# A change to a kernel

A Trainium2 kernel in Tile. Each change is traced through the code before it is run; then its result is given, and at the end why.

## The inputs

From the reference program:

~~~python
kernel_name = 'mk_hybrid_d1_jaxref_r4_5baa11'
~~~

The reference program's inputs, by name, type and shape:

~~~text
L0_attn_a_x: float32 [1, 4096, 256]
L0_attn_a_Wi: float32 [256, 256]
L0_attn_a_bi: float32 [256]
L0_attn_a_Wf: float32 [256, 256]
L0_attn_a_bf: float32 [256]
L0_attn_a_Wo: float32 [256, 256]
L0_attn_a_bo: float32 [256]
L0_attn_a_Ws: float32 [256, 256]
L0_attn_a_bs: float32 [256]
L0_attn_a_gamma: float32 [256]
L0_attn_a_beta: float32 [256]
L0_attn_b_Wq: float32 [256, 256]
L0_attn_b_bq: float32 [256]
L0_attn_b_Wk: float32 [256, 256]
L0_attn_b_bk: float32 [256]
L0_attn_b_Wv: float32 [256, 256]
L0_attn_b_bv: float32 [256]
L0_attn_b_Wo: float32 [256, 256]
L0_attn_b_bo: float32 [256]
L0_ffn_W_r: float32 [256, 256]
L0_ffn_W_k: float32 [256, 256]
L0_ffn_W_v: float32 [256, 256]
L0_ffn_mu_r: float32 [256]
L0_ffn_mu_k: float32 [256]
~~~

## The kernel

This version passes the check below.

~~~python
from contextlib import ExitStack
import numpy as np
import concourse.bass as bass
import concourse.tile as tile
from concourse import mybir
from concourse.masks import make_identity
from concourse._compat import with_exitstack
F32 = mybir.dt.float32
F32R = mybir.dt.float32r
BF16 = mybir.dt.bfloat16
AF = mybir.ActivationFunctionType
ALU = mybir.AluOpType
AX = mybir.AxisListType
PSUM = bass.MemoryType.PSUM
DRAM = bass.MemoryType.DRAM
P = 128
T = 4096
D = 256
NB = 8
QB = 512
HB = 256
HD = 16
NG = 4
EPS = 1e-5
NEG = -3e38
RINGS = 6, 8
SETS = 2, 3
EARLY = 3
PACE = 40, 60, 200
FIRST = [0, 1], [2, 3], [4, 5, 6]
PRESET = 30
LAG = 8
MARGIN = 12
VW = 16 * (HD + 1) + 15
@with_exitstack
def hybrid_kernel(ctx: ExitStack, tc: tile.TileContext, x, w_s4, w_ffn, w_att, cvec, rvec, out):
    nc = tc.nc
    consts = ctx.enter_context(tc.tile_pool(name="consts", bufs=1))
    dram = ctx.enter_context(tc.tile_pool(name="dram", bufs=1, space=DRAM))
    small = ctx.enter_context(tc.tile_pool(name="small", bufs=2))
    att = ctx.enter_context(tc.tile_pool(name="att", bufs=1))
    psum = ctx.enter_context(tc.tile_pool(name="psum", bufs=1, space=PSUM))
    BI, BF, BO, BS, MUR, MUK, BQ, BK = range(8)
    GAM, BET, BV, BOA = range(4)
    WI, WF, WO, WS = range(4)
    WR, WK, WV = range(3)
    AQ, AK, AV, AO = range(4)
    nh = QB // HB * NB
    nj = HB // P
    kd = [dram.tile([8, 2, 48, QB], F32, name=f"kd{b}") for b in range(NB)]
    qd = [dram.tile([8, 2, 48, QB], F32, name=f"qd{b}") for b in range(NB)]
    vd = [dram.tile([P, 4, VW], F32, name=f"vd{b}") for b in range(NB)]
    x2d = [dram.tile([P, nj, D], F32, name=f"x2d{h}") for h in range(nh)]
    od = [dram.tile([P, 4, D], F32, name=f"od{b}") for b in range(NB)]
    turns = {"st": FIRST[0], "mx": FIRST[1], "o": [7], "dense": [5, 6, 0, 3, 1, 4, 2]}
    taken = dict.fromkeys(turns, 0)
    def bank(who, shape, name):
        i = turns[who][taken[who] % len(turns[who])]
        taken[who] += 1
        return psum.tile(shape, F32, tag=f"b{i}", name=name)
    def set_turns(who, banks):
        turns[who], taken[who] = banks, 0
    ident = consts.tile([P, P], F32, name="ident")
    make_identity(nc, ident)
    cv = consts.tile([P, 8, 2], F32, name="cv")
    nc.scalar.dma_start(cv, cvec)
    rv = consts.tile([P, 4, D], F32, name="rv")
    hb = consts.tile([P, 3, 2], F32, name="hb")
    nc.vector.tensor_scalar(hb, cv[:, 0:3, :], 0.5, None, ALU.mult)
    omu = consts.tile([P, 2, 2], F32, name="omu")
    nc.vector.tensor_scalar(omu, cv[:, MUR:MUK + 1, :], -1.0, 1.0, ALU.mult, ALU.add)
    mhalf = consts.tile([P, 4], F32, name="mhalf")
    nc.gpsimd.memset(mhalf, -0.5)
    carry = [consts.tile([P, 2, 1], F32, name=f"carry{i}") for i in range(2)]
    for t in carry:
        nc.gpsimd.memset(t, 0.0)
    ident_bf = consts.tile([P, P], BF16, name="ident_bf")
    nc.vector.tensor_copy(ident_bf, ident)
    mask_bf = consts.tile([P, P], BF16, name="mask_bf")
    nc.gpsimd.memset(mask_bf, 0.0)
    nc.gpsimd.affine_select(mask_bf, mask_bf, [[-1, P]], ALU.is_ge, NEG, base=0, channel_multiplier=1)
    class Dense:
        def __init__(self, work, bufs, who):
            self.work, self.bufs, self.who = work, bufs, who
        def tile(self, shape, tag, name, dtype=F32):
            return self.work.tile(shape, dtype, tag=tag, bufs=self.bufs.get(tag, 1), name=name)
        def parts(self, tag, n):
            return self.tile([P, 2, 2, HB], tag, f"{tag}_{n}", F32R)
        def copy(self, dst, src):
            if state["max"] == len(units) - 1:
                nc.vector.tensor_copy(dst, src)
            else:
                nc.scalar.copy(dst, src)
        def split_weights(self, pool, src, name, eng, raw="u"):
            hi = pool.tile([P, 2, D], F32R, name=f"{name}_hi")
            lo = pool.tile([P, 2, D], F32R, name=f"{name}_lo")
            raw = self.tile([P, 2, D], raw, f"{name}_raw")
            eng.dma_start(raw, src)
            nc.scalar.copy(hi, raw)
            nc.vector.tensor_tensor(lo, raw, hi.bitcast(F32), ALU.subtract)
            return hi, lo
        def normalise(self, dst, src, n):
            mv = small.tile([P, nj, 2], F32, tag=f"mv{n[0]}", name=f"mv_{n}")
            for j in range(nj):
                st = small.tile([P, 6], F32, tag=f"st{n[0]}", name=f"st_{n}_{j}")
                nc.vector.bn_stats(st, src[:, j])
                nc.vector.bn_aggr(mv[:, j], st)
            rs = small.tile([P, nj], F32, tag=f"rs{n[0]}", name=f"rs_{n}")
            nc.gpsimd.tensor_scalar(rs, mv[:, :, 1], EPS, None, ALU.add)
            nc.gpsimd.tensor_tensor(rs, rs, mhalf[:, 0:nj], ALU.pow)
            nm = small.tile([P, nj], F32, tag=f"nm{n[0]}", name=f"nm_{n}")
            nc.vector.scalar_tensor_tensor(nm, mv[:, :, 0], -1.0, rs, ALU.mult, ALU.mult)
            for j in range(nj):
                if state["max"] == len(units) - 1:
                    nc.vector.tensor_scalar(dst[:, j], src[:, j], rs[:, j:j + 1], nm[:, j:j + 1], ALU.mult, ALU.add)
                else:
                    nc.scalar.activation(dst[:, j], src[:, j], AF.Identity, bias=nm[:, j:j + 1], scale=rs[:, j:j + 1])
        def turn(self, src, n):
            ps = bank(self.who, [P, 2, HB], f"tp_{n}")
            for c in range(2):
                for j in range(nj):
                    nc.tensor.transpose(ps[:, c, j * P:(j + 1) * P], src[:, j, c * P:(c + 1) * P], ident)
            return ps
        def split(self, t, src, eng):
            self.copy(t[:, 0], src)
            eng.tensor_tensor(t[:, 1], src, t[:, 0].bitcast(F32), ALU.subtract)
        def turn_split(self, src, tag, n):
            t = self.parts(tag, n)
            self.split(t, self.turn(src, n), nc.vector)
            return t
        def project(self, w, t, n):
            ps = bank(self.who, [P, 2, HB], f"pj_{n}")
            terms = [(a, b, c) for c in range(2) for a, b in ((0, 0), (1, 0), (0, 1))]
            for e in range(2):
                for i, (a, b, c) in enumerate(terms):
                    nc.tensor.matmul(ps[:, e], w[a][:, c, e * P:(e + 1) * P], t[:, b, c], start=(i == 0), stop=(i == 5))
            return ps
        def project_tok(self, t, w, n):
            ps = bank(self.who, [P, nj, D], f"pt_{n}")
            terms = [(a, b, c) for c in range(2) for a, b in ((0, 0), (1, 0), (0, 1))]
            for j in range(nj):
                for k, (a, b, c) in enumerate(terms):
                    nc.tensor.matmul(ps[:, j], t[:, b, c, j * P:(j + 1) * P], w[a][:, c], start=(k == 0), stop=(k == 5))
            return ps
        def ffn(self, dst, src, which, w, n):
            u = self.tile([P, nj, D], "u", f"fu_{n}")
            self.normalise(u, src, f"f{n}")
            ut = self.tile([P, 2, HB + 1], "fut", f"fut_{n}")
            nc.gpsimd.tensor_copy(ut[:, :, 0:1], carry[which])
            self.copy(ut[:, :, 1:HB + 1], self.turn(u, f"f{n}"))
            yield
            nc.gpsimd.tensor_copy(carry[which], ut[:, :, HB:HB + 1])
            mixed = {}
            for m in (1, 0):
                mx = self.tile([P, 2, HB], "mx", f"mx{m}_{n}")
                for c in range(2):
                    if state["max"] == len(units) - 1:
                        nc.vector.tensor_scalar(mx[:, c], ut[:, c, 0:HB], omu[:, m, c:c + 1], None, ALU.mult)
                    else:
                        nc.scalar.activation(mx[:, c], ut[:, c, 0:HB], AF.Copy, scale=omu[:, m, c:c + 1])
                    nc.vector.scalar_tensor_tensor(mx[:, c], ut[:, c, 1:HB + 1], cv[:, MUR + m, c:c + 1], mx[:, c],
                                                   ALU.mult, ALU.add)
                mixed[m] = self.parts(f"mix{m}", n)
                self.split(mixed[m], mx, nc.gpsimd)
            ps = self.project(w[WK], mixed[1], f"k{n}")
            k = self.tile([P, 2, HB], "k", f"k_{n}")
            nc.scalar.activation(k, ps, AF.Relu)
            nc.vector.tensor_tensor(k, k, k, ALU.mult)
            ka = self.parts("ka", n)
            self.split(ka, k, nc.vector)
            yield
            ps = self.project_tok(mixed[0], w[WR], f"r{n}")
            r = self.tile([P, nj, D], "r", f"r_{n}")
            nc.scalar.activation(r, ps, AF.Tanh, scale=0.5)
            yield
            ps = self.project_tok(ka, w[WV], f"v{n}")
            nc.vector.scalar_tensor_tensor(r, r, 1.0, ps, ALU.add, ALU.mult)
            nc.vector.scalar_tensor_tensor(dst, r, 0.5, src, ALU.mult, ALU.add)
    def in_periods(order, n):
        running = {}
        for k in range(n + max(d for _, d in order)):
            for stage, d in order:
                h = k - d
                if 0 <= h < n:
                    if (stage, h) not in running:
                        running[stage, h] = stage(h)
                    while next(running[stage, h], None) is False:
                        yield False
                    yield
    ring, sets = [], []
    def add_tiles(pool, nring, nsets):
        for _ in range(nsets):
            i = add_tiles.sets
            add_tiles.sets += 1
            qs = [pool.tile([P, QB], F32R, name=f"q{i}{h}") for h in range(4)]
            for t in qs:
                nc.gpsimd.memset(t.bitcast(F32), 0.0)
            sets.append(qs)
        for _ in range(nring):
            i = add_tiles.ring
            add_tiles.ring += 1
            kt = pool.tile([P, 2, QB], F32R, name=f"kr{i}")
            nc.gpsimd.memset(kt.bitcast(F32), 1.0)
            ring.append((kt, pool.tile([P, 4, 83], F32, name=f"vr{i}")))
    add_tiles.sets = add_tiles.ring = 0
    mst = [att.tile([P, 4, 32], F32, name=f"mst{i}") for i in range(2)]
    units = [(g, b) for b in range(min(EARLY, NB)) for g in range(NG)]
    units += [(g, b) for g in range(NG) for b in range(EARLY, NB)]
    kv, qset = {}, {}
    pieces = {"n": 0}
    ready = {}
    state = {"searched": 0, "loaded": 0, "max": -1, "main": -1, "credit": 0.0, "fill": 0.0, "ahead": False, "p": 0}
    last_pe = [None]
    later = []
    def in_turn(ins):
        if last_pe[0] is not None:
            tc.add_manual_dep(ins.ins, last_pe[0].ins.name, mybir.DependencyInfo(
                mybir.DependencyClass.NoSync, mybir.DependencyReason.DATA), reason="in_turn")
        last_pe[0] = ins
    def load_ahead():
        while state["loaded"] < len(units):
            g, b = units[state["loaded"]]
            missing = [c for c in range(b + 1) if (g, c) not in kv]
            if b not in ready or len(ring) < len(missing) or not sets:
                return
            for c in missing:
                kt, v = kv[g, c] = ring.pop(0)
                for half in range(2):
                    nc.sync.dma_start(kt[64 * half + 2:64 * half + 50].bitcast(F32),
                                      kd[c][2 * g:2 * g + 2, half].rearrange("a r t -> r a t"))
            qs = qset[g, b] = sets.pop(0)
            for h in range(4):
                r0 = 64 * (h % 2)
                nc.gpsimd.memset(qs[h][r0:r0 + 2].bitcast(F32), 0.0)
                nc.sync.dma_start(qs[h][r0 + 2:r0 + 50].bitcast(F32), qd[b][2 * g + h // 2, h % 2])
            for c in missing:
                nc.sync.dma_start(kv[g, c][1], vd[c][:, :, 68 * g:68 * g + 83])
            state["loaded"] += 1
    def unit_max(g, b):
        n = f"{g}{b}"
        qs = qset[g, b]
        mp = small.tile([P, 16, 8], F32, tag="mp", name=f"mp{n}")
        for h in range(4):
            for j in range(4):
                q = qs[h][:, j * P:(j + 1) * P]
                for c in range(b + 1):
                    ps = bank("mx", [P, QB], f"mx{n}_{h}_{j}_{c}")
                    keys = kv[g, c][0][:, h // 2]
                    w = QB
                    if c < b:
                        in_turn(nc.tensor.matmul(ps, q, keys, start=True, stop=True))
                    else:
                        w = (j + 1) * P
                        w2 = max(w, 256)
                        in_turn(nc.tensor.matmul(ps[:, 0:w2], q, keys[:, 0:w2], start=True, stop=False))
                        in_turn(nc.tensor.matmul(ps[:, w - P:w], ident_bf, mask_bf, start=False, stop=True))
                    nc.vector.tensor_reduce(mp[:, 4 * j + h, c:c + 1], ps[:, 0:w], AX.X, ALU.max)
                    yield
        m = small.tile([P, 4, 4], F32, tag="m", name=f"m{n}")
        nc.vector.tensor_reduce(m.rearrange("p a b -> p (a b)"), mp[:, :, 0:b + 1], AX.X, ALU.max)
        ms = mst[units.index((g, b)) % 2]
        hi = small.tile([P, 4, 4], F32R, tag="mhi", name=f"mhi{n}")
        nc.vector.tensor_scalar(hi, m, -1.0, None, ALU.mult)
        nc.vector.tensor_copy(ms[:, :, 0:8:2], hi.bitcast(F32))
        nc.vector.scalar_tensor_tensor(ms[:, :, 1:8:2], m, -1.0, hi.bitcast(F32), ALU.mult, ALU.subtract)
        def finish():
            pt = bank("mx", [P, QB], f"mt{n}")
            for j in range(4):
                in_turn(nc.tensor.transpose(pt[0:32, j * P:(j + 1) * P], ms[:, j], ident))
            mr = small.tile([8, QB], F32R, tag="mr", bufs=1, name=f"mr{n}")
            nc.scalar.copy(mr, pt[0:8])
            for h in range(4):
                r0 = 64 * (h % 2)
                nc.sync.dma_start(qs[h][r0:r0 + 2].bitcast(F32), mr[2 * h:2 * h + 2].bitcast(F32))
        later.append([6, (g, b), finish])
    def all_max():
        for i, (g, b) in enumerate(units):
            while state["loaded"] <= i or (not state["ahead"] and pieces["n"] < ready[b] + LAG):
                yield False
            for _ in unit_max(g, b):
                yield True
            state["max"] = i
    stream = all_max()
    def search(n):
        for _ in range(n):
            more = next(stream, False)
            state["searched"] += more
            if not more:
                return False
        return True
    def pass_time(upto=None):
        for item in list(later):
            item[0] -= 1
            if item[0] <= 0 or item[1] == upto:
                later.remove(item)
                item[2]()
    fillers = []
    front_pools, back_pools = ExitStack(), ExitStack()
    late = {}
    def widen():
        if not late:
            front_pools.close()
            late["more"] = back_pools.enter_context(tc.tile_pool(name="more", bufs=1, reuse_waits="tile"))
            late["back"] = back_pools.enter_context(tc.tile_pool(name="back", bufs=1, reuse_waits="tile"))
            add_tiles(late["more"], RINGS[1], SETS[1])
            state["ahead"] = True
            load_ahead()
    def fill(n):
        for _ in range(n):
            while fillers:
                try:
                    if next(fillers[0]) is not False:
                        pieces["n"] += 1
                    break
                except StopIteration:
                    fillers.pop(0)
            if not fillers:
                if len(turns["mx"]) < 4:
                    set_turns("mx", [3, 4, 5, 6])
                    set_turns("st", [0, 1, 2])
                    widen()
                return
            load_ahead()
    weights = [(att, f"p{i}") for i in range(3)]
    def unit_main(i, search_rate, fill_rate):
        g, b = units[i]
        n = f"{g}{b}"
        qs = qset[g, b]
        o = bank("o", [P, QB], f"o{n}")
        nk = 4 * b + 4
        pend = []
        batch = len(weights) // 2
        def values(i, kb, kj, q0, p):
            for h in range(4):
                in_turn(nc.tensor.matmul(o[32 * h:32 * h + 32, q0:], kv[g, kb][1][:, kj, 17 * h:17 * h + 32],
                                         p[:, h, q0:], start=(i == 0), stop=(i == nk - 1), tile_position=(0, 32 * h)))
        order = list(range(4 * b, nk)) + list(range(4 * b))
        for i, kt in enumerate(order):
            kb, kj = divmod(kt, 4)
            q0 = kj * P if kb == b else 0
            s0 = min(q0, 256)
            pool, tag = weights[state["p"] % len(weights)]
            state["p"] += 1
            p = pool.tile([P, 4, QB], F32, tag=tag, name=f"p{n}_{kt}")
            for h in range(4):
                st = bank("st", [P, QB], f"s{n}_{kt}_{h}")
                in_turn(nc.tensor.matmul(st[:, s0:], kv[g, kb][0][:, h // 2, kj * P:(kj + 1) * P], qs[h][:, s0:],
                                         start=True, stop=True))
                state["credit"] += search_rate(4 * i + h)
                k = int(state["credit"])
                state["credit"] -= k
                search(k)
                state["fill"] += fill_rate(4 * i + h)
                k = int(state["fill"])
                state["fill"] -= k
                fill(k)
                pass_time()
                nc.scalar.activation(p[:, h, q0:], st[:, q0:], AF.Exp, scale=0.25)
            if kb == b:
                nc.gpsimd.affine_select(p[:, :, q0:q0 + P], p[:, :, q0:q0 + P], [[0, 4], [1, P]], ALU.is_ge, 0.0,
                                        base=0, channel_multiplier=-1)
            pend.append((i, kb, kj, q0, p))
            if len(pend) >= 2 * batch:
                for args in pend[:batch]:
                    values(*args)
                del pend[:batch]
        for args in pend:
            values(*args)
        ot = att.tile([P, QB], F32, tag="ot", name=f"ot{n}")
        nc.scalar.copy(ot, o)
        def finish():
            pt = bank("mx", [P, 4, P], f"ott{n}")
            for j in range(4):
                in_turn(nc.tensor.transpose(pt[:, j], ot[:, j * P:(j + 1) * P], ident))
            ptv = pt.rearrange("p j (h w) -> p j h w", w=32)
            rc = small.tile([P, 4, 4], F32, tag="rc", name=f"rc{n}")
            nc.vector.reciprocal(rc, ptv[:, :, :, 16])
            if g == NG - 1 and b in whole:
                oa = whole[b][:, :, 64 * g:64 * g + 64]
            else:
                oa = att.tile([P, 4, 64], F32, tag="oa", bufs=2, name=f"oa{n}")
            nc.vector.tensor_tensor(oa.rearrange("p j (h w) -> p j h w", w=16), ptv[:, :, :, 0:16],
                                    rc.unsqueeze(3).to_broadcast([P, 4, 4, 16]), ALU.mult)
            if b not in whole:
                nc.sync.dma_start(od[b][:, :, 64 * g:64 * g + 64], oa)
            done[b] = done.get(b, 0) + 1
        later.append([6, ("o", g, b), finish])
        sets.append(qset.pop((g, b)))
        if b < EARLY or b == NB - 1:
            ring.extend(kv.pop((g, c)) for c in range(b + 1))
        load_ahead()
    whole = {}
    done = {}
    fr = front_pools.enter_context(tc.tile_pool(name="front", bufs=1, reuse_waits="tile"))
    de = Dense(fr, {"x": 4, "hl": 2, "u": 2, "su": 3, "ut": 2, "y": 2, "x1": 2, "x2": 2, "fut": 2}, "dense")
    ws4, wffn, watt = {}, {}, {}
    xs = {}
    def load_x(h):
        if h < nh:
            xs[h] = de.tile([P, nj, D], "x", f"x_{h}")
            nc.sync.dma_start(xs[h], x[h * HB:(h + 1) * HB].rearrange("(j p) d -> p j d", p=P))
    load_x(0)
    for i, nm, eng, raw in ((WS, "ws", nc.sync, "u"), (WI, "wi", nc.scalar, "u"), (WF, "wf", nc.sync, "x1"),
                            (WO, "wo", nc.scalar, "x1")):
        ws4[i] = de.split_weights(fr, w_s4[:, i], nm, eng, raw)
    nc.scalar.dma_start(rv, rvec.partition_broadcast(P))
    for h in (1, 2):
        load_x(h)
    for i, nm, raw in ((WK, "wk", "x2"), (WR, "wr", "x2"), (WV, "wv", "u")):
        wffn[i] = de.split_weights(consts, w_ffn[:, i], nm, nc.sync, raw)
    for i, nm, raw in ((AQ, "aq", "u"), (AK, "ak", "x2"), (AV, "av", "x2")):
        watt[i] = de.split_weights(fr, w_att[:, i], nm, nc.sync, raw)
    vstage = fr.tile([P, nj, VW], F32, name="vstage")
    nc.gpsimd.memset(vstage, 1.0)
    hlast = [None]
    x1s, x2s = {}, {}
    us, uts, ys = {}, {}, {}
    def enter(h):
        u = us[h] = de.tile([P, nj, D], "su", f"u_{h}")
        de.normalise(u, xs[h], f"a{h}")
        nc.gpsimd.tensor_tensor(xs[h], xs[h], rv[:, BET:BET + 1].to_broadcast([P, nj, D]), ALU.add)
        uts[h] = de.turn_split(u, "ut", f"a{h}")
        load_x(h + 3)
        yield
    def recur(h):
        ut = uts.pop(h)
        g = {}
        for i in (WS, WI, WF, WO):
            ps = de.project(ws4[i], ut, f"g{h}_{i}")
            g[i] = de.tile([P, 2, HB], "y" if i == WO else f"g{i}", f"g{i}_{h}")
            for e in range(2):
                if i == WS:
                    nc.scalar.activation(g[i][:, e], ps[:, e], AF.Tanh, bias=cv[:, BS, e:e + 1])
                else:
                    nc.scalar.activation(g[i][:, e], ps[:, e], AF.Tanh, bias=hb[:, i, e:e + 1], scale=0.5)
            if i == WI:
                nc.vector.scalar_tensor_tensor(g[WS], g[WI], 1.0, g[WS], ALU.add, ALU.mult)
            if i == WF:
                nc.gpsimd.tensor_scalar(g[WF], g[WF], 0.5, 0.5, ALU.mult, ALU.add)
                hs = de.tile([P, 2, HB], "h", f"h{h}")
                for e in range(2):
                    nc.vector.tensor_tensor_scan(hs[:, e], g[WF][:, e], g[WS][:, e],
                                                 0.0 if h == 0 else hlast[0][:, e], ALU.mult, ALU.add)
                hlast[0] = small.tile([P, 2, 1], F32, tag="hl", name=f"hl{h}")
                nc.gpsimd.tensor_copy(hlast[0], hs[:, :, HB - 1:HB])
            if i == WO:
                ys[h] = g[WO]
                nc.vector.scalar_tensor_tensor(ys[h], g[WO], 1.0, hs, ALU.add, ALU.mult)
            yield
    def leave(h):
        xt, u, y = xs.pop(h), us.pop(h), ys.pop(h)
        ps = bank("dense", [P, nj, D], f"zp_{h}")
        for j in range(nj):
            for c in range(2):
                nc.tensor.transpose(ps[:, j, c * P:(c + 1) * P], y[:, c, j * P:(j + 1) * P], ident)
        nc.vector.scalar_tensor_tensor(u, ps, 0.25, u, ALU.mult, ALU.add)
        de.normalise(u, u, f"z{h}")
        nc.gpsimd.tensor_tensor(u, u, rv[:, GAM:GAM + 1].to_broadcast([P, nj, D]), ALU.mult)
        x1s[h] = de.tile([P, nj, D], "x1", f"x1_{h}")
        nc.gpsimd.tensor_tensor(x1s[h], u, xt, ALU.add)
        yield
    def first_ffn(h):
        x2s[h] = de.tile([P, nj, D], "x2", f"x2_{h}")
        yield from de.ffn(x2s[h], x1s.pop(h), 0, wffn, f"1{h}")
        nc.sync.dma_start(x2d[h], x2s[h])
    def qkv(h):
        b, t0 = h // 2, HB * (h % 2)
        u = de.tile([P, nj, D], "u", f"u3_{h}")
        de.normalise(u, x2s.pop(h), f"c{h}")
        ut = de.turn_split(u, "u3t", f"c{h}")
        yield
        for w, bias, dst, isk in ((AK, BK, kd[b], True), (AQ, BQ, qd[b], False)):
            ps = de.project(watt[w], ut, f"qk{h}_{w}")
            for e in range(2):
                hl = de.tile([P, 2, HB], "hl", f"hl{h}_{e}_{w}", F32R)
                hi, lo = hl[:, 0], hl[:, 1]
                nc.scalar.activation(hi, ps[:, e], AF.Identity, bias=cv[:, bias, e:e + 1])
                nc.vector.scalar_tensor_tensor(lo, ps[:, e], cv[:, bias, e:e + 1], hi.bitcast(F32), ALU.add, ALU.subtract)
                for k, t in enumerate((hi, lo, hi) if isk else (hi, hi, lo)):
                    nc.sync.dma_start(
                        dst[4 * e:4 * e + 4, :, 16 * k:16 * k + 16, t0:t0 + HB].rearrange("a h r t -> (a h) r t"),
                        t.bitcast(F32))
            yield
        ps = de.project_tok(ut, watt[AV], f"v{h}")
        nc.vector.tensor_tensor(
            vstage[:, :, 0:272].rearrange("p j (h w) -> p j h w", w=17)[:, :, :, 0:16],
            ps.rearrange("p j (h w) -> p j h w", w=16),
            rv[:, BV].rearrange("p (h w) -> p h w", w=16).unsqueeze(1).to_broadcast([P, nj, 16, 16]), ALU.add)
        nc.sync.dma_start(vd[b][:, nj * (h % 2):nj * (h % 2) + nj], vstage)
        if h % 2:
            ready[b] = pieces["n"]
        yield
    E, R, L, F, Q = enter, recur, leave, first_ffn, qkv
    fillers.append(in_periods([(R, 1), (F, 3), (Q, 4), (R, 1), (F, 3), (Q, 4), (R, 1), (F, 2), (Q, 4), (R, 1),
                               (E, 0), (Q, 4), (L, 1), (F, 2)], nh))
    fill(PRESET)
    for t in mst:
        nc.gpsimd.memset(t, 0.0)
    add_tiles(att, RINGS[0], SETS[0])
    while 0 not in ready:
        fill(1)
    fill(LAG)
    load_ahead()
    set_turns("dense", FIRST[2])
    def back(bk):
        wo = bk.split_weights(late["back"], w_att[:, AO], "ao", nc.sync)
        x3s = {}
        def project_out(h):
            b, j0 = h // 2, nj * (h % 2)
            while done.get(b) != NG:
                yield False
            if b not in whole:
                whole[b] = bk.tile([P, 4, D], "oa", f"boa{b}")
                nc.sync.dma_start(whole[b], od[b])
            oa = whole[b][:, j0:j0 + nj]
            x3 = x3s[h] = bk.tile([P, nj, D], "x", f"x3{h}")
            nc.sync.dma_start(x3, x2d[h])
            oat = bk.turn_split(oa, "oat", f"o{h}")
            nc.gpsimd.tensor_tensor(x3, x3, rv[:, BOA:BOA + 1].to_broadcast([P, nj, D]), ALU.add)
            yield
            ps = bk.project_tok(oat, wo, f"ao{h}")
            nc.vector.tensor_tensor(x3, ps, x3, ALU.add)
            yield
        def second_ffn(h):
            x3 = x3s.pop(h)
            yield from bk.ffn(x3, x3, 1, wffn, f"2{h}")
            nc.sync.dma_start(out[h * HB:(h + 1) * HB].rearrange("(j p) d -> p j d", p=P), x3)
        O, F = project_out, second_ffn
        return in_periods([(F, 1), (O, 0), (F, 1), (O, 0), (F, 1), (F, 0)], nh)
    for i, (g, b) in enumerate(units):
        while state["max"] < i:
            if not search(1):
                fill(1)
            pass_time()
        pass_time((g, b))
        ns = 16 * (b + 1)
        if i == NG * EARLY - 1:
            fill(10 ** 6)
            widen()
        need = sum(16 * (c + 1) for _, c in units[:i + 2]) - state["searched"]
        rate = max((need + MARGIN) / ns, 1.0 if b >= EARLY else 0.0)
        if i == NG * EARLY:
            bk = Dense(late["back"], {"x": 2, "oa": 2}, "dense")
            fillers.append(back(bk))
        if b >= EARLY:
            busy = g == NG - 1 or g == 0 and b < EARLY + 2
            set_turns("mx", [3, 4, 5] if busy else [3, 4, 5, 6])
            set_turns("dense", [6] if busy else [])
        if b >= EARLY and g == NG - 1:
            whole[b] = bk.tile([P, 4, D], "oa", f"boa{b}")
            nc.sync.dma_start(whole[b][:, :, 0:64 * g], od[b][:, :, 0:64 * g])
        if i == len(units) - 1:
            set_turns("dense", [6, 3, 4, 5])
        if b < EARLY:
            unit_main(i, lambda k: rate, lambda k: PACE[b] / ns / NG)
        else:
            unit_main(i, lambda k: rate, lambda k: (18 if g == 0 else 14) / ns if busy else 0.0)
        state["main"] = i
    for item in list(later):
        item[2]()
    set_turns("dense", [6, 3, 4, 5, 0, 1, 2])
    while fillers:
        fill(1)
    back_pools.close()
def kernel(**inputs):
    import concourse.bacc as bacc
    from concourse.bass_utils import run_bass_kernel_spmd
    a = {k: np.asarray(v) for k, v in inputs.items()}
    def mat(w):
        return w.reshape(2, P, D).transpose(1, 0, 2)
    arrays = {
        "x": a["L0_attn_a_x"].reshape(T, D),
        "w_s4": np.stack([mat(a["L0_attn_a_" + n]) for n in ("Wi", "Wf", "Wo", "Ws")], 1),
        "w_ffn": np.stack([mat(a["L0_ffn_" + n].T) for n in ("W_r", "W_k", "W_v")], 1),
        "w_att": np.stack([mat(a["L0_attn_b_" + n].T) for n in ("Wq", "Wk", "Wv", "Wo")], 1),
        "cvec": np.stack([a[n].reshape(2, P).T for n in (
            "L0_attn_a_bi", "L0_attn_a_bf", "L0_attn_a_bo", "L0_attn_a_bs", "L0_ffn_mu_r", "L0_ffn_mu_k",
            "L0_attn_b_bq", "L0_attn_b_bk")], 1),
        "rvec": np.stack([a[n] for n in ("L0_attn_a_gamma", "L0_attn_a_beta", "L0_attn_b_bv", "L0_attn_b_bo")], 0),
    }
    nc = bacc.Bacc("TRN2", target_bir_lowering=False, num_devices=1)
    feed, args = {}, []
    for n, v in arrays.items():
        v = np.ascontiguousarray(v)
        feed[f"in_{n}_dram"] = v
        args.append(nc.dram_tensor(f"in_{n}_dram", v.shape, mybir.dt.from_np(v.dtype), kind="ExternalInput").ap())
    args.append(nc.dram_tensor("out_0_dram", (T, D), F32, kind="ExternalOutput").ap())
    with tile.TileContext(nc) as tc:
        hybrid_kernel(tc, *args)
    r = run_bass_kernel_spmd(nc, [feed], core_ids=[0])
    return r.results[0]["out_0_dram"].reshape(1, T, D)
~~~

## The check

Each version is built for the chip and then run in the instruction-level simulator with its race detector on. The run must end, and the outputs must be finite and agree with the reference within bounds. A version can fail by a data race, a semaphore race, a deadlock, NaN or inf, wrong values, a read of memory that it has not written, or a refusal by the build. The simulator fills memory that was never written with NaN and refuses most reads of bytes that still belong to an earlier tile. Tile gives a tile its slot at its first write; tiles of one tag take their slots in the order in which the code first writes them, while other ready work may be reordered; a deadlock over slots is found when the kernel is built. The race detector takes semaphore waits and drains, with what follows from them, as order. Queue order serves between TensorE's matmuls and transposes, except in the row-tile case below; on another engine it does not order a compute instruction's write after an earlier compute instruction's read, whatever the distance. It also counts as data races, when nothing orders them, two engines on one PSUM bank and 32-partition quadrant, reads included; two matmuls from different row tiles of one tiling mode into one bank and quadrant; and two Pool instructions in which different Q7 cores both read or both write the same 16 partitions, the cores being counted from each operand's start partition. A wait on an engine's compute instruction covers its earlier compute instructions. Most reads of SBUF or PSUM bytes last written under another tensor's name are refused, padding included.

## Change 1, to the kernel above

~~~diff
--- before.py
+++ after.py
@@ -28,6 +28,8 @@
 EARLY = 3
 PACE = 40, 60, 200
 FIRST = [0, 1], [2, 3], [4, 5, 6]
+FIRSTN = 5
+SECN = 13
 PRESET = 30
 LAG = 8
 MARGIN = 12
@@ -79,6 +81,10 @@
     mask_bf = consts.tile([P, P], BF16, name="mask_bf")
     nc.gpsimd.memset(mask_bf, 0.0)
     nc.gpsimd.affine_select(mask_bf, mask_bf, [[-1, P]], ALU.is_ge, NEG, base=0, channel_multiplier=1)
+    splits, firsts = [], []
+    def after(ins, first):
+        tc.add_manual_dep(ins.ins, first.ins.name, mybir.DependencyInfo(
+            mybir.DependencyClass.NoSync, mybir.DependencyReason.DATA), reason="after")
     class Dense:
         def __init__(self, work, bufs, who):
             self.work, self.bufs, self.who = work, bufs, who
@@ -87,7 +93,7 @@
         def parts(self, tag, n):
             return self.tile([P, 2, 2, HB], tag, f"{tag}_{n}", F32R)
         def copy(self, dst, src):
-            if state["max"] == len(units) - 1:
+            if light_on_dve():
                 nc.vector.tensor_copy(dst, src)
             else:
                 nc.scalar.copy(dst, src)
@@ -96,25 +102,34 @@
             lo = pool.tile([P, 2, D], F32R, name=f"{name}_lo")
             raw = self.tile([P, 2, D], raw, f"{name}_raw")
             eng.dma_start(raw, src)
-            nc.scalar.copy(hi, raw)
-            nc.vector.tensor_tensor(lo, raw, hi.bitcast(F32), ALU.subtract)
+            def split():
+                ins = nc.scalar.copy(hi, raw)
+                if name != "ws":
+                    after(ins, firsts[-1])
+                after(nc.vector.tensor_tensor(lo, raw, hi.bitcast(F32), ALU.subtract), firsts[-3])
+            splits.append(split)
             return hi, lo
         def normalise(self, dst, src, n):
             mv = small.tile([P, nj, 2], F32, tag=f"mv{n[0]}", name=f"mv_{n}")
             for j in range(nj):
                 st = small.tile([P, 6], F32, tag=f"st{n[0]}", name=f"st_{n}_{j}")
-                nc.vector.bn_stats(st, src[:, j])
+                ins = nc.vector.bn_stats(st, src[:, j])
+                if n != "a0":
+                    after(ins, firsts[0])
                 nc.vector.bn_aggr(mv[:, j], st)
             rs = small.tile([P, nj], F32, tag=f"rs{n[0]}", name=f"rs_{n}")
-            nc.gpsimd.tensor_scalar(rs, mv[:, :, 1], EPS, None, ALU.add)
+            nc.vector.tensor_scalar(rs, mv[:, :, 1], EPS, None, ALU.add)
             nc.gpsimd.tensor_tensor(rs, rs, mhalf[:, 0:nj], ALU.pow)
             nm = small.tile([P, nj], F32, tag=f"nm{n[0]}", name=f"nm_{n}")
-            nc.vector.scalar_tensor_tensor(nm, mv[:, :, 0], -1.0, rs, ALU.mult, ALU.mult)
+            ins = nc.vector.scalar_tensor_tensor(nm, mv[:, :, 0], -1.0, rs, ALU.mult, ALU.mult)
+            firsts.append(ins)
             for j in range(nj):
-                if state["max"] == len(units) - 1:
+                if light_on_dve():
                     nc.vector.tensor_scalar(dst[:, j], src[:, j], rs[:, j:j + 1], nm[:, j:j + 1], ALU.mult, ALU.add)
                 else:
-                    nc.scalar.activation(dst[:, j], src[:, j], AF.Identity, bias=nm[:, j:j + 1], scale=rs[:, j:j + 1])
+                    ins = nc.scalar.activation(dst[:, j], src[:, j], AF.Identity, bias=nm[:, j:j + 1],
+                                               scale=rs[:, j:j + 1])
+                    firsts.append(ins)
         def turn(self, src, n):
             ps = bank(self.who, [P, 2, HB], f"tp_{n}")
             for c in range(2):
@@ -123,6 +138,8 @@
             return ps
         def split(self, t, src, eng):
             self.copy(t[:, 0], src)
+            if state["main"] == len(units) - 1:
+                eng = nc.vector
             eng.tensor_tensor(t[:, 1], src, t[:, 0].bitcast(F32), ALU.subtract)
         def turn_split(self, src, tag, n):
             t = self.parts(tag, n)
@@ -148,13 +165,12 @@
             ut = self.tile([P, 2, HB + 1], "fut", f"fut_{n}")
             nc.gpsimd.tensor_copy(ut[:, :, 0:1], carry[which])
             self.copy(ut[:, :, 1:HB + 1], self.turn(u, f"f{n}"))
-            yield
             nc.gpsimd.tensor_copy(carry[which], ut[:, :, HB:HB + 1])
             mixed = {}
             for m in (1, 0):
                 mx = self.tile([P, 2, HB], "mx", f"mx{m}_{n}")
                 for c in range(2):
-                    if state["max"] == len(units) - 1:
+                    if light_on_dve():
                         nc.vector.tensor_scalar(mx[:, c], ut[:, c, 0:HB], omu[:, m, c:c + 1], None, ALU.mult)
                     else:
                         nc.scalar.activation(mx[:, c], ut[:, c, 0:HB], AF.Copy, scale=omu[:, m, c:c + 1])
@@ -162,6 +178,7 @@
                                                    ALU.mult, ALU.add)
                 mixed[m] = self.parts(f"mix{m}", n)
                 self.split(mixed[m], mx, nc.gpsimd)
+            yield
             ps = self.project(w[WK], mixed[1], f"k{n}")
             k = self.tile([P, 2, HB], "k", f"k_{n}")
             nc.scalar.activation(k, ps, AF.Relu)
@@ -176,6 +193,8 @@
             ps = self.project_tok(ka, w[WV], f"v{n}")
             nc.vector.scalar_tensor_tensor(r, r, 1.0, ps, ALU.add, ALU.mult)
             nc.vector.scalar_tensor_tensor(dst, r, 0.5, src, ALU.mult, ALU.add)
+    def light_on_dve():
+        return state["max"] == len(units) - 1 and state["main"] < len(units) - 1
     def in_periods(order, n):
         running = {}
         for k in range(n + max(d for _, d in order)):
@@ -406,12 +425,11 @@
     nc.scalar.dma_start(rv, rvec.partition_broadcast(P))
     for h in (1, 2):
         load_x(h)
-    for i, nm, raw in ((WK, "wk", "x2"), (WR, "wr", "x2"), (WV, "wv", "u")):
-        wffn[i] = de.split_weights(consts, w_ffn[:, i], nm, nc.sync, raw)
-    for i, nm, raw in ((AQ, "aq", "u"), (AK, "ak", "x2"), (AV, "av", "x2")):
-        watt[i] = de.split_weights(fr, w_att[:, i], nm, nc.sync, raw)
     vstage = fr.tile([P, nj, VW], F32, name="vstage")
     nc.gpsimd.memset(vstage, 1.0)
+    def split_weights():
+        while splits:
+            splits.pop(0)()
     hlast = [None]
     x1s, x2s = {}, {}
     us, uts, ys = {}, {}, {}
@@ -493,7 +511,17 @@
     E, R, L, F, Q = enter, recur, leave, first_ffn, qkv
     fillers.append(in_periods([(R, 1), (F, 3), (Q, 4), (R, 1), (F, 3), (Q, 4), (R, 1), (F, 2), (Q, 4), (R, 1),
                                (E, 0), (Q, 4), (L, 1), (F, 2)], nh))
-    fill(PRESET)
+    fill(1)
+    split_weights()
+    fill(FIRSTN)
+    for i, nm, raw in ((WK, "wk", "x2"), (WR, "wr", "x2"), (WV, "wv", "u")):
+        wffn[i] = de.split_weights(consts, w_ffn[:, i], nm, nc.sync, raw)
+    split_weights()
+    fill(SECN)
+    for i, nm, raw in ((AQ, "aq", "u"), (AK, "ak", "x2"), (AV, "av", "x2")):
+        watt[i] = de.split_weights(fr, w_att[:, i], nm, nc.sync, raw)
+    split_weights()
+    fill(PRESET - 1 - FIRSTN - SECN)
     for t in mst:
         nc.gpsimd.memset(t, 0.0)
     add_tiles(att, RINGS[0], SETS[0])
@@ -504,7 +532,12 @@
     set_turns("dense", FIRST[2])
     def back(bk):
         wo = bk.split_weights(late["back"], w_att[:, AO], "ao", nc.sync)
+        split_weights()
         x3s = {}
+        def load_x2(h):
+            x3s[h] = bk.tile([P, 4, D], "oa", f"x3{h}")[:, 0:nj] if h == nh - 1 else bk.tile([P, nj, D], "x", f"x3{h}")
+            nc.sync.dma_start(x3s[h], x2d[h])
+            return x3s[h]
         def project_out(h):
             b, j0 = h // 2, nj * (h % 2)
             while done.get(b) != NG:
@@ -513,8 +546,7 @@
                 whole[b] = bk.tile([P, 4, D], "oa", f"boa{b}")
                 nc.sync.dma_start(whole[b], od[b])
             oa = whole[b][:, j0:j0 + nj]
-            x3 = x3s[h] = bk.tile([P, nj, D], "x", f"x3{h}")
-            nc.sync.dma_start(x3, x2d[h])
+            x3 = x3s[h] if h in x3s else load_x2(h)
             oat = bk.turn_split(oa, "oat", f"o{h}")
             nc.gpsimd.tensor_tensor(x3, x3, rv[:, BOA:BOA + 1].to_broadcast([P, nj, D]), ALU.add)
             yield
@@ -543,18 +575,20 @@
             bk = Dense(late["back"], {"x": 2, "oa": 2}, "dense")
             fillers.append(back(bk))
         if b >= EARLY:
-            busy = g == NG - 1 or g == 0 and b < EARLY + 2
+            busy = g >= NG - 2
             set_turns("mx", [3, 4, 5] if busy else [3, 4, 5, 6])
             set_turns("dense", [6] if busy else [])
         if b >= EARLY and g == NG - 1:
             whole[b] = bk.tile([P, 4, D], "oa", f"boa{b}")
             nc.sync.dma_start(whole[b][:, :, 0:64 * g], od[b][:, :, 0:64 * g])
         if i == len(units) - 1:
-            set_turns("dense", [6, 3, 4, 5])
+            set_turns("dense", [6, 4, 5])
+            set_turns("mx", [4, 5])
+            set_turns("st", [0, 1, 2, 3])
         if b < EARLY:
             unit_main(i, lambda k: rate, lambda k: PACE[b] / ns / NG)
         else:
-            unit_main(i, lambda k: rate, lambda k: (18 if g == 0 else 14) / ns if busy else 0.0)
+            unit_main(i, lambda k: rate, lambda k: (6 if g < 3 else 13) / ns if busy else 0.0)
         state["main"] = i
     for item in list(later):
         item[2]()
~~~

### Trace

1. The diff in order.
 - Constants FIRSTN=5 and SECN=13.
 - Lists `splits` and `firsts`, and a helper `after` that adds a NoSync edge.
 - `copy`, `normalise` and the mix step choose their engine by `light_on_dve()`.
 - The weight split (ACT copy, DVE subtract) is put off in a closure, with edges to `firsts[-1]` and `firsts[-3]`.
 - `normalise`: EPS add moves from Pool to DVE, and `bn_stats` gets an edge to `firsts[0]`.
 - `split`: DVE at the tail.
 - `ffn`: first yield moves below the mixing.
 - wffn and watt are loaded between fills (tags x2, u).
 - `load_x2`: tile h=15 takes tag "oa".
 - `busy` becomes g >= 2, with new fill rates. The last unit gets dense [6,4,5], mx [4,5], st [0,1,2,3].

2. Does `firsts` hold what the indices want? `fill(1)` runs only E(0), since k=0 admits only d=0. `normalise` with n="a0" skips the edge and appends nm (DVE), then two activations (ACT). So `firsts[-3]` is DVE and `firsts[-1]` is ACT, which match the DVE subtract and the ACT copy. `firsts[0]` is the DVE nm, matching `bn_stats`. Every NoSync edge is within one engine and points to an earlier instruction. At `back(bk)`, i=12, the last normalise was in the front, with `state["max"]` below the last unit, so the triple still holds. The data dependencies themselves come from Tile.

3. Are weights written before use? After E0, the first `split_weights()` writes ws4, and R0 follows. Fills 1..5 are R0 four times and E1. Then wffn is split. SECN=13: L0 (1); k=2 gives R1,R1,R1,F0,R1,E2,L1,F0 (8); k=3 gives R2,F0,R2,F0 (4). F0's first use of wffn, `w[WK]`, is in its second segment, after the split. Q0 is at k=4, after watt. The rest is 30-1-5-13=11 fills, so PRESET is kept.

4. Can the raw tiles deadlock on slots? E0 uses "su", so the first two are freed by splits traced before wv_raw. Tag x1: wf_raw, wo_raw, then x1_0 in L0, after the splits. Tag x2 (2): wk_raw, wr_raw, x2_0, ak_raw, av_raw. x2_0 is first written in F0's fourth segment, the 13th fill, so it is live when ak_raw comes. av_raw can take ak_raw's slot after its split. That split waits for the z1 activation at most, which depends on none of the attention weights. Were x2_0's slot needed instead, it is freed by Q0's `normalise` and the x2d store, neither of which needs watt. No cycle.

5. Does the moved yield break buffers? Segment 1 now writes mx, mix1 and mix0 (one buffer each). In the front, F(h-1) runs segments 3 and 4 at the start of period k, and F(h) segment 1 follows at the first (F,2). In `back`, (F,1) occurs three times before (F,0). So mix0 of h-1 is read earlier in the code. The carry is read into column 0 and then rewritten from column HB, in that order. `ffn` still has three yields, four segments, so the period table still fits.

6. Operand legality: `mv[:, :, 1]` to rs on DVE is SBUF with an immediate. Pool pow follows on SBUF, and Pool touches no PSUM. `split` at the tail uses DVE on SBUF or one PSUM input, which the Trainium skill's PSUM page allows.

7. Fills of `back`: k=0 takes 3, each middle period 6, the last 3: 96. Group 2 gives 5*6=30: 27 through k=4, then F4, O5, F4. So boa2 has been read before whole[3] is made; one fill less by rounding still covers O5. In (3,3) four useful fills follow, then `yield False` until done[3]. In (3,4), about 12 fills cover h=6 and 7, and similarly later. whole[5] needs boa3's slot, read by O7; whole[6] needs whole[4], read by O9; whole[7] needs whole[5], read by O11 during (3,6). Each read is coded earlier.

8. The x3 tile of h=15: [P,4,D] sliced to 0:2, tag "oa". Its slot comes from whole[6], last read by O13; O15 comes after in the code. whole[7] keeps the other slot. The DMA writes both j rows, and only those are read by `ffn` and the out store, so no stale bytes are read. It adds no space.

9. Could `bank("dense")` be asked with an empty list? For g=0 and 1 the fill rate is 0.0, leaving `fill(1)` in the main loop when `search` fails. By i=13 the rate (need+12)/ns has searched the next unit, if loaded. Ring tiles number 14: group 0 takes 8, (1,3) takes 4, (1,4) and (1,5) one each. Five sets exist, and sets are freed only at the end of `unit_main`, where `load_ahead` is called. So removing the group 0 fills removes no load. Not reached.

10. Last unit banks: all maxima are searched, because the loop demands max >= i, and its mt transpose is forced by `pass_time((g, b))`. mx then serves only the ott transposes. Dense shares 4 and 5 with them; each dense tile's readers are coded before the next yield, and project_out waits for `done`. ott of (3,6) depends on no dense result. Bank 3's old mx readers are reductions already coded. Tile serialises same-bank use through the tags. `fill` could reset turns only with empty fillers, but periods 14 to 16 remain.

11. Late tiles in `consts` and `front` total the same as before. `att` is likewise added to after `front` is opened, by `add_tiles(att, ...)`.

12. Nothing followed led to a failure. The riskiest access is x3 of h=15 in an "oa" slot, closed by O13's read of whole[6] preceding O15. A small doubt stays over slot order around av_raw and the new edges. The forecast is a pass.

Verdict before the run: it passes the check (chance of passing: 87 in 100).

### Result

The version passed the check.

## Why change 1 passed

A near version deadlocked:

~~~text
DeadlockException: Deadlock detected!
Tile boa2_21630 (needed by I-21631, InstDMACopy from kernel.py::547) is waiting for a slot of tag 'oa' of pool 'back' (bufs=2); all of that tag's slots are held by boa3_20592, boa4_21478.
Tile x35_21927 (needed by I-21928, InstDMACopy from kernel.py::539) is waiting for a slot of tag 'x' of pool 'back' (bufs=2); all of that tag's slots are held by x33_21345, x34_21632.
Tile mx37_1_0_3_23670 (needed by I-23671, InstMatmult from kernel.py::270) is waiting for a slot of tag 'b5' of pool 'psum' (bufs=1); all of that tag's slots are held by ott35_23636.
[cut]
~~~

From that version to this one:

~~~diff
--- before.py
+++ after.py
@@ -166,5 +166,4 @@
             nc.gpsimd.tensor_copy(ut[:, :, 0:1], carry[which])
             self.copy(ut[:, :, 1:HB + 1], self.turn(u, f"f{n}"))
-            yield
             nc.gpsimd.tensor_copy(carry[which], ut[:, :, HB:HB + 1])
             mixed = {}
@@ -180,4 +179,5 @@
                 mixed[m] = self.parts(f"mix{m}", n)
                 self.split(mixed[m], mx, nc.gpsimd)
+            yield
             ps = self.project(w[WK], mixed[1], f"k{n}")
             k = self.tile([P, 2, HB], "k", f"k_{n}")
@@ -576,5 +576,5 @@
             fillers.append(back(bk))
         if b >= EARLY:
-            busy = g == NG - 1
+            busy = g >= NG - 2
             set_turns("mx", [3, 4, 5] if busy else [3, 4, 5, 6])
             set_turns("dense", [6] if busy else [])
@@ -589,5 +589,5 @@
             unit_main(i, lambda k: rate, lambda k: PACE[b] / ns / NG)
         else:
-            unit_main(i, lambda k: rate, lambda k: (18 if g == 0 else 20) / ns if busy else 0.0)
+            unit_main(i, lambda k: rate, lambda k: (6 if g < 3 else 13) / ns if busy else 0.0)
         state["main"] = i
     for item in list(later):
~~~

The easiest place to break is tag `oa` of pool `back`, with two slots. `project_out` writes boa0, boa1 and boa2, but each group 3 unit also writes its own `whole[b]` before its fills. Slots go out in code order, and boa3 keeps its slot until O6 and O7, so boa2 must be written, and read by O4 and O5, before boa4 takes the other slot.

`busy = g >= NG - 2` with `(6 if g < 3 else 13) / ns` keeps this right. Five group 2 units give about 5*6=30 fills. O4 writes boa2 at fill 23 and O5 reads it at fill 29, before `whole[3]` is made. Later, boa5 waits on O7, boa6 on O9 and boa7 on O11, each coded earlier.

The near version had `busy = g == NG - 1` and rate 20. Nothing was filled in group 2, and (3,3) gave 20 fills, ending three short of O4's first. `whole[4]` was then written first. The message shows it: boa2_21630 waits while boa3_20592 and boa4_21478 hold both slots. boa3 is freed only by O6 and O7, coded after O4. The waits of x35 and mx37 likely follow from it.

The rule comes from the check's text (slot at first write, in code order) and the message; the counts come from the code. The moved yields leave four `ffn` segments, so these counts do not change.

The trace in hindsight. The forecast was right. Step 7 decided it, with the real cause: 96 fills in all, 27 through k=4, then F4, O5, F4, and four useful fills in (3,3) before the `done` wait. All of these recount correctly. Step 8 covers the h=15 tile on the same tag. The doubt left in step 12 over av_raw's slot and the new NoSync edges is settled for build and simulator by the pass. Step 9 rests partly on search keeping ahead, with no full count; the pass settles that for this schedule only. Nothing here was run on a chip.

To carry over. When a change moves or re-rates filler work that shares a slot tag with tiles written at fixed points, count the fills up to each fixed point and check that, before it, every earlier tile of that tag is written and the readers of the tile whose slot is taken there are coded.
